# Sync-engine streaming of the later experts' weight chunks: issue order of the loads and the confirmations that publish them

A Trainium2 kernel in raw Bass, reviewed for correctness before it was run.

## The reference

~~~python
import numpy as np
import jax
import jax.numpy as jnp
def _softmax(x, axis=-1):
    return jax.nn.softmax(x, axis=axis)
def _gelu(x):
    return jax.nn.gelu(x, approximate=True)
def _silu(x):
    return jax.nn.silu(x)
def _sigmoid(x):
    return jax.nn.sigmoid(x)
def _layernorm(x, axis=-1, eps=1e-05):
    m = jnp.mean(x, axis=axis, keepdims=True)
    v = jnp.var(x, axis=axis, keepdims=True)
    return (x - m) / jnp.sqrt(v + eps)
def _scatter_add(tgt, idx, src, axis=0):
    return tgt.at[idx].add(src)
def _segment_sum(src, seg, n):
    return jax.ops.segment_sum(src, seg, n)
kernel_name = 'mk_adaln_ffn_d1_seqx_r4_291817'
def setup_inputs(seed: int=0):
    np.random.seed(seed)
    _w = jnp.asarray
    def _rec_inputs():
        import jax
        import jax.numpy as jnp
        _rk = jax.random.key(seed)
        x = 7.22e-05 + 1 * jax.random.normal(jax.random.fold_in(_rk, 1), (2, 1024, 256), jnp.float32)
        _lenS = 1024 - jax.random.randint(jax.random.fold_in(_rk, 7), (2,), 0, max(1, 1024 // 4) + 1, jnp.int32)
        _lenS2 = 1024 - jax.random.randint(jax.random.fold_in(_rk, 8), (2,), 0, max(1, 1024 // 4) + 1, jnp.int32)
        cond_8 = jax.random.uniform(jax.random.fold_in(_rk, 11), (2, 8), jnp.float32, 0.0, 0.999837)
        return (x, cond_8)
    x, cond_8 = _rec_inputs()
    def _L0_cond_setup():
        import jax, jax.numpy as jnp
        import numpy as np
        key = jax.random.key(seed)
        k1, k2, k3, k4, k5 = jax.random.split(key, 5)
        B, N, T, O, G = (32, 64, 256, 256, 8)
        x = jax.random.normal(k1, (B, N, T), dtype=jnp.float32)
        y = jax.random.uniform(k2, (B, G), dtype=jnp.float32)
        weight = jax.random.normal(k3, (G, O, T), dtype=jnp.float32) * (1.0 / np.sqrt(T))
        mask = jax.random.uniform(k4, (O, T), dtype=jnp.float32)
        bias = jax.random.normal(k5, (O,), dtype=jnp.float32)
        return {'x': x, 'y': y, 'weight': weight, 'mask': mask, 'bias': bias}
    _L0_cond_all = _L0_cond_setup()
    _L0_cond_in = {k: v for k, v in _L0_cond_all.items() if k in ('weight', 'mask', 'bias')}
    del _L0_cond_all
    def _L0_ffn_setup():
        import jax, jax.numpy as jnp
        import numpy as np
        B, S, D, H, E = (4, 512, 256, 1024, 8)
        key = jax.random.key(seed)
        ks = jax.random.split(key, 8)
        s_d = 1.0 / np.sqrt(D)
        s_h = 1.0 / np.sqrt(H)
        return {'x': jax.random.normal(ks[0], (B, S, D), dtype=jnp.float32), 'gate_w': jax.random.uniform(ks[1], (E, D), jnp.float32, -s_d, s_d), 'gate_b': jax.random.uniform(ks[2], (E,), jnp.float32, -s_d, s_d), 'w1': jax.random.uniform(ks[3], (E, H, D), jnp.float32, -s_d, s_d), 'b1': jax.random.uniform(ks[4], (E, H), jnp.float32, -s_d, s_d), 'w2': jax.random.uniform(ks[5], (E, D, H), jnp.float32, -s_h, s_h), 'b2': jax.random.uniform(ks[6], (E, D), jnp.float32, -s_h, s_h)}
    _L0_ffn_all = _L0_ffn_setup()
    _L0_ffn_in = {k: v for k, v in _L0_ffn_all.items() if k in ('gate_w', 'gate_b', 'w1', 'b1', 'w2', 'b2')}
    del _L0_ffn_all
    return {'x': x, 'cond_8': cond_8, 'L0_cond_weight': _L0_cond_in['weight'], 'L0_cond_mask': _L0_cond_in['mask'], 'L0_cond_bias': _L0_cond_in['bias'], 'L0_ffn_gate_w': _L0_ffn_in['gate_w'], 'L0_ffn_gate_b': _L0_ffn_in['gate_b'], 'L0_ffn_w1': _L0_ffn_in['w1'], 'L0_ffn_b1': _L0_ffn_in['b1'], 'L0_ffn_w2': _L0_ffn_in['w2'], 'L0_ffn_b2': _L0_ffn_in['b2']}
def reference(x, cond_8, L0_cond_weight, L0_cond_mask, L0_cond_bias, L0_ffn_gate_w, L0_ffn_gate_b, L0_ffn_w1, L0_ffn_b1, L0_ffn_w2, L0_ffn_b2):
    import jax
    import jax.numpy as jnp
    def _L0_cond_ref(x, y, weight, mask, bias):
        import jax, jax.numpy as jnp
        import numpy as np
        masked_w = weight * mask[None, :, :]
        w_bot = jnp.einsum('bg,got->bot', y, masked_w)
        return jnp.einsum('bnt,bot->bno', x, w_bot) + bias
    def _L0_ffn_ref(x, gate_w, gate_b, w1, b1, w2, b2):
        import jax, jax.numpy as jnp
        import numpy as np
        B, S, D, H, E = (4, 512, 256, 1024, 8)
        b, s, d = x.shape
        xf = x.reshape(-1, d)
        logits = xf @ gate_w.T + gate_b
        top1 = jnp.argmax(logits, axis=-1)
        out = jnp.zeros_like(xf)
        n_experts = w1.shape[0]
        for e in range(n_experts):
            h = jax.nn.relu(xf @ w1[e].T + b1[e])
            y = h @ w2[e].T + b2[e]
            out = out + jnp.where((top1 == e)[:, None], y, jnp.zeros((), y.dtype))
        return out.reshape(b, s, d)
    x = x + _L0_ffn_ref(_L0_cond_ref(x, cond_8, L0_cond_weight, L0_cond_mask, L0_cond_bias), L0_ffn_gate_w, L0_ffn_gate_b, L0_ffn_w1, L0_ffn_b1, L0_ffn_w2, L0_ffn_b2)
    return x
_drawn_inputs = setup_inputs
def setup_inputs(seed=0):
    import zlib
    import numpy as np
    out = dict(_drawn_inputs(seed))
    spreads = {}
    factors = {'L0_ffn_b1': 4.216, 'L0_ffn_b2': 3.278}
    for name, (base, spread) in spreads.items():
        noise = np.random.default_rng([zlib.crc32(name.encode()), seed]).standard_normal(out[name].shape)
        drawn = base * np.exp(spread * noise) if base else spread * noise
        out[name] = jnp.asarray(drawn.astype(out[name].dtype))
    for name, factor in factors.items():
        out[name] = (out[name] * factor).astype(out[name].dtype)
    return out
~~~

## The kernel before

This version passed the check below.

~~~python
from contextlib import ExitStack
import concourse.bass as bass
from concourse import mybir
ALU = mybir.AluOpType
ACT = mybir.ActivationFunctionType
AX = mybir.AxisListType
F32 = mybir.dt.float32
F16 = mybir.dt.float16
BF16 = mybir.dt.bfloat16
I32 = mybir.dt.int32
P = 128
B, S, D = 2, 1024, 256
E, H, G = 8, 1024, 8
TOK = B * S
TT = TOK // P
TPB = S // P
KD = D // P
KH = H // P
SLOT_TILES = TOK // P + E - 1
ST = SLOT_TILES + 1
NT = SLOT_TILES + 3
CW = KD * D
CH = 1024
CPL = D * H // P // CH
CPE = 2 * CPL
CHUNKS = E * CPE
AHEAD = 4
LOADED = 2 * CPE
EARLY = 4
PER_TILE = 2
WSCALE = 64.0
RING = 6
HALF = KH * P // 2
SURE = TOK // P
LOOPS = (SURE - 2) // RING
AFTER = 2 + LOOPS * RING
STORES = ((0, 6), (6, 10), (10, 13), (13, 15), (15, 16))
assert EARLY == AHEAD
X16_PLACE = CHUNKS - LOADED
IN_FLIGHT = 3
WARM = 8
EP = 32
CG = P // EP
FIRST_STORES = 2
XC = S // CG
def build(nc, x_t, x_rows, cond_y, cond_w, cond_mask, cond_bias, gate_t, gate_b, w_all, b1, b2, out):
    both_rows = nc.dram_tensor("both_rows", [TOK, 2 * D], F32, kind="Internal").ap()
    with ExitStack() as ctx:
        def sb(name, shape, dt=F32):
            return ctx.enter_context(nc.sbuf_tensor(name, shape, dt))
        def sem(name):
            return ctx.enter_context(nc.semaphore(name))
        wsp = sb("wsp", [P, (CHUNKS + AHEAD) * 2 * CH], F16)
        def place32(n):
            return wsp[:, bass.ds(n * 2 * CH, 2 * CH)].bitcast(F32)
        def hi_of(n):
            return wsp[:, bass.ds(n * 2 * CH, CH)]
        def lo_of(n):
            return wsp[:, bass.ds(n * 2 * CH + CH, CH)]
        at = (CHUNKS + AHEAD - 2 * CPE) * 2 * CH
        condw = wsp[:, at:at + CPE * 2 * CH].bitcast(F32).rearrange("p (g n) -> p g n", g=G)
        at += CPE * 2 * CH
        xT = wsp[:, at:at + CPE * 2 * CH].bitcast(F32).rearrange("p (k n) -> p k n", k=KD)
        x16 = wsp[:, X16_PLACE * 2 * CH:(X16_PLACE + 4) * 2 * CH].rearrange("p (a k n) -> p a k n", a=2, k=KD)
        stage = sb("stage", [P, TT * D + 5 * CW])
        xf = stage[:, 0:TT * D].rearrange("p (t n) -> p t n", n=D)
        at = TT * D
        wbot = stage[:, at:at + 2 * CW].rearrange("p (b k n) -> p b k n", b=B, k=KD)
        oh_slot = stage[:, at:at + TT * P // 2].bitcast(F16).rearrange("p (t n) -> p t n", t=TT)
        at += 2 * CW
        w_t = stage[:, at:at + 2 * CW].bitcast(F16).rearrange("p (b a n) -> p b a n", b=B, a=2)
        at += 2 * CW
        mask = stage[:, at:at + CW]
        w1s = stage[:, 0:2 * CPL * CH].bitcast(F16).rearrange("p (b n) -> p b n", b=2)
        hT = sb("hT", [P, 2, 2, KH * P], F16)
        tables = hT[:, :, :, :].rearrange("p b a n -> p (b a n)").bitcast(F32)
        y_diag = tables[:, 0:G * P].rearrange("p (g n) -> p g n", g=G)
        taken = [0]
        def table(words):
            taken[0] += words
            assert taken[0] <= 2 * KH * P
            return tables[:, taken[0] - words:taken[0]]
        logits_t = table(B * XC)
        pick = table(TT * E).rearrange("p (t e) -> p t e", e=E)
        per_tile = table(E * TT)
        upto = table(E * TT).rearrange("p (e t) -> p e t", e=E)
        place = table(E * TT).rearrange("p (e t) -> p e t", e=E)
        sel = table(TT * ST).rearrange("p (t n) -> p t n", n=ST)
        tok_rhs = table(TT * ST // 2).bitcast(F16).rearrange("p (t n) -> p t n", n=ST)
        past = table(NT * E).rearrange("p (t e) -> p t e", e=E)
        b2_all = sb("b2_all", [P, E, D])
        y_all = sb("y_all", [P, B * G])
        gate = sb("gate", [P, KD, CG * EP])
        bias_col = sb("bias_col", [P, KD])
        gate_w = sb("gate_w", [P, B, KD * EP])
        logit_bias = sb("logit_bias", [P, 1])
        gate_bias = sb("gate_bias", [P, 1])
        b1_col = sb("b1_col", [P, E * KH])
        ident = sb("ident", [P, P])
        ones = sb("ones", [P, E * TT])
        before = sb("before", [P, P], BF16)
        ones_h = sb("ones_h", [P, P], BF16)
        iota_r = sb("iota_r", [P, P], F16)
        e_less_8 = sb("e_less_8", [P, E])
        tile_no = sb("tile_no", [P, ST])
        tile_at = sb("tile_at", [P, NT])
        usual_goal = sb("usual_goal", [P, NT])
        tok_no = sb("tok_no", [P, TT])
        best = sb("best", [P, TT])
        first = sb("first", [P, TT])
        oh = sb("oh", [P, E, TT], BF16)
        count = sb("count", [P, E])
        padded_i = sb("padded_i", [P, 2, E], I32)
        padded = sb("padded", [P, E])
        ends = sb("ends", [P, E])
        offs = sb("offs", [P, 3, E])
        slot_f = sb("slot_f", [P, TT])
        slot_i = sb("slot_i", [P, 3, TT], I32)
        slot_lo = sb("slot_lo", [P, TT])
        slot_hi = sb("slot_hi", [P, TT])
        warm = sb("warm", [P, 1])
        tok_of_slot = sb("tok_of_slot", [P, ST], I32)
        tile_e = sb("tile_e", [P, NT])
        goal_f = sb("goal_f", [P, 2, NT])
        same = sb("same", [P, NT])
        packed = sb("packed", [P, 4, ST])
        tile_expert = sb("tile_expert", [P, ST], I32)
        tile_plan = sb("tile_plan", [P, ST], I32)
        tiles_used = sb("tiles_used", [P, 2], I32)
        rows_in = sb("rows_in", [P, RING, 2 * D])
        xg, res = rows_in[:, :, 0:D], rows_in[:, :, D:2 * D]
        xs = sb("xs", [P, 2, 2, D], F16)
        psum = ctx.enter_context(nc.psum_tensor("psum", [P, 8, 512], F32))
        ps_prefix = psum[:, 0, 0:E * TT]
        ps_xT = [psum[:, 7 * n, 0:D] for n in range(2)]
        ps_wT = [psum[:, 1, :], psum[:, 2, :]]
        ps_gate = [psum[:, 3, 0:KD * EP], psum[:, 0, 0:KD * EP]]
        ps_gate_bias = psum[:, 7, 0:1]
        ps_logits_t = [psum[:, 5 + b, 0:XC] for b in range(B)]
        ps_logits = psum[:, 3, 0:TT * EP]
        ps_wbot1 = psum[:, 4, :]
        ps_count, ps_tok = psum[:, 0, E * TT:2 * E * TT], psum[:, 0, 2 * E * TT:2 * E * TT + ST]
        ps_rows = [psum[:, 4 + n, 0:D] for n in range(4)]
        ps_h = [[psum[:, 1 + 2 * n + q, :] for q in range(2)] for n in range(2)]
        ps_y = [psum[:, 5 + n, 0:D] for n in range(2)]
        ld_y, ld_mask, ld_small, ld_b1, ld_b2 = map(sem, ["ld_y", "ld_mask", "ld_small", "ld_b1", "ld_b2"])
        ld_cw = [sem(f"ld_cw{n}") for n in range(4)]
        ld_x = [sem(f"ld_x{n}") for n in range(B)]
        ld_chunk = [sem(f"ld_chunk{n}") for n in range(CPE)]
        landed = sem("landed")
        consts = sem("consts")
        pool_step = sem("pool_step")
        y_diag_ready = sem("y_diag_ready")
        wbot1_ps = sem("wbot1_ps")
        wbot0_ready = sem("wbot0_ready")
        wbot1_ready = sem("wbot1_ready")
        wT_ps = sem("wT_ps")
        wT_ready = sem("wT_ready")
        wT_lo_ready = sem("wT_lo_ready")
        x16_hi_ready = sem("x16_hi_ready")
        x16_lo_ready = [sem(f"x16_lo_ready{n}") for n in range(4)]
        primed = sem("primed")
        y_seeded = sem("y_seeded")
        h_seeded = sem("h_seeded")
        gate_ps = sem("gate_ps")
        gate_w_ready = sem("gate_w_ready")
        gate_bias_ps = sem("gate_bias_ps")
        logit_bias_ready = sem("logit_bias_ready")
        logits_t_ps = sem("logits_t_ps")
        logits_t_ready = sem("logits_t_ready")
        logits_ps = sem("logits_ps")
        rows_ps = sem("rows_ps")
        rows_ready = sem("rows_ready")
        rows_stored = [sem(f"rows_stored{n}") for n in range(len(STORES))]
        hi_ready = sem("hi_ready")
        lo_late = sem("lo_late")
        oh_ready = sem("oh_ready")
        rank_ps = sem("rank_ps")
        dve_step = sem("dve_step")
        tok_rhs_ready = sem("tok_rhs_ready")
        tok_ps = sem("tok_ps")
        experts_known = sem("experts_known")
        routed = sem("routed")
        x_in = [sem(f"x_in{n}") for n in range(RING)]
        x_stored = sem("x_stored")
        stored = [sem(f"stored{n}") for n in range(RING)]
        xT_ps = sem("xT_ps")
        xhi_ready = sem("xhi_ready")
        xlo_ready = sem("xlo_ready")
        w1_ready = sem("w1_ready")
        h_ps = sem("h_ps")
        hhi_ready = sem("hhi_ready")
        hlo_ready = sem("hlo_ready")
        y_ps = sem("y_ps")
        y_ready = sem("y_ready")
        N_CONST = 10
        RANKS_AFTER = 3
        HIGH_AFTER = (2, 6, 10)
        def quarter(q):
            return slice(q * TOK // 4, (q + 1) * TOK // 4)
        def late(i, n):
            return not isinstance(i, int) or i >= n
        class Plan:
            def __init__(self, eng, i):
                word = eng.value_load(tile_plan[0:1, bass.ds(i + 1, 1)], min_val=0, max_val=(1 << 18) - 1)
                self.expert, self.next_expert = word & 7, (word >> 3) & 7
                self.goal, self.next_goal = (word >> 6) & 31, (word >> 11) & 31
                self.same, self.next_same = (word >> 16) & 1, (word >> 17) & 1
        def following_plan(eng, i, plan):
            return None if isinstance(i, int) and i == SLOT_TILES - 1 else Plan(eng, i + 1)
        def split_chunks(eng, split, done, goal):
            more = goal - done
            with eng.If(more > 0):
                with eng.Fori(0, more) as m:
                    split(nc.s_assert_within(done + m, 0, CHUNKS - EARLY - 1, skip_runtime_bounds_check_because=
                                             "done + m < goal, which is at most CHUNKS - EARLY"))
            with eng.Else():
                eng.nop()
        def if_used(eng, used, i, work):
            if not isinstance(i, int) or i < SURE:
                work()
            elif i < SLOT_TILES:
                with eng.If(used > i):
                    work()
                with eng.Else():
                    eng.nop()
        def load_used(eng):
            return eng.value_load(tiles_used[0:1, 1:2], min_val=SURE, max_val=SLOT_TILES)
        def slot_tiles(eng, tile, plans=True):
            plan = tile(0, 0, 0, 1, plans and Plan(eng, 0))
            tile(1, 1, 1, 1, plan)
            with eng.Fori(0, LOOPS) as j:
                plan = plans and Plan(eng, RING * j + 2)
                for u in range(RING):
                    plan = tile(RING * j + 2 + u, u % 2, (2 + u) % RING, j + 1 + (2 + u) // RING, plan)
            plan = plans and Plan(eng, AFTER)
            for i in range(AFTER, SLOT_TILES):
                plan = tile(i, i % 2, i % RING, i // RING + 1, plan)
        block = ctx.enter_context(nc.Block())
        @block.sync
        def _(sp):
            sp.dma_start(y_all[:, :], cond_y.partition_broadcast(P)).then_inc(ld_y, 16)
            for n in range(4):
                sp.dma_start(condw[:, 2 * n:2 * n + 2, :], cond_w[n]).then_inc(ld_cw[n], 16)
            sp.dma_start(mask, cond_mask).then_inc(ld_mask, 16)
            for b in range(B):
                sp.dma_start(xT[:, :, b * S:(b + 1) * S], x_t[:, :, b * S:(b + 1) * S]).then_inc(ld_x[b], 16)
            def load_chunk(e, q):
                src = w_all[bass.ds(e, 1), :, q * CH:(q + 1) * CH].rearrange("o p n -> (o p) n")
                sp.dma_start(place32(e * CPE + q + AHEAD), src).then_inc(ld_chunk[q], 16)
            def confirm(q, turn):
                sp.wait_ge(ld_chunk[q], 16 * turn)
                sp.sem_inc(landed, 1)
            def store_rows(n):
                t, end = STORES[n]
                sp.wait_ge(rows_ready, end)
                sp.dma_start(both_rows[t * P:end * P, 0:D].rearrange("(t p) d -> p t d", p=P),
                             xf[:, t:end, :]).then_inc(rows_stored[n], 16)
            for q in range(CPE):
                load_chunk(0, q)
            for e in range(1, LOADED // CPE):
                for q in range(CPE):
                    confirm(q, e)
                    load_chunk(e, q)
            for n in range(len(STORES)):
                store_rows(n)
            for q in range(CPE):
                confirm(q, LOADED // CPE)
            sp.wait_ge(x_in[0], 16)
            sp.wait_ge(wbot0_ready, 1)
            sp.wait_ge(wbot1_ready, 1)
            sp.wait_ge(rows_ps, TT)
            for n in range(len(STORES)):
                sp.wait_ge(rows_stored[n], 16)
            for q in range(IN_FLIGHT):
                load_chunk(LOADED // CPE, q)
            sp.dma_start(b2_all[:, :, :], b2.partition_broadcast(P)).then_inc(ld_b2, 16)
            with sp.Fori(LOADED // CPE, E - 1) as e:
                for q in range(CPE):
                    confirm(q, e + 1)
                    load_chunk(e + (q + IN_FLIGHT) // CPE, (q + IN_FLIGHT) % CPE)
            for q in range(CPE):
                confirm(q, E)
                if q + IN_FLIGHT < CPE:
                    load_chunk(E - 1, q + IN_FLIGHT)
        @block.gpsimd
        def _(pool):
            g = nc.gpsimd
            g.memset(ident[:, :], 0.0).then_inc(pool_step, 1)
            g.memset(ones_h[:, :], 1.0).then_inc(pool_step, 1)
            pool.wait_ge(pool_step, 2)
            g.affine_select(out=ident[:, :], in_=ident[:, :], compare_op=ALU.not_equal, fill=1.0, base=0,
                            pattern=[[-1, P]], channel_multiplier=1).then_inc(consts, 1)
            g.memset(ones[:, :], 1.0).then_inc(consts, 1)
            g.affine_select(out=before[:, :], in_=ones_h[:, :], compare_op=ALU.is_gt, fill=0.0, base=0,
                            pattern=[[1, P]], channel_multiplier=-1).then_inc(consts, 1)
            def iota(t, pattern, base=0, cm=0):
                g.iota(t, pattern, base=base, channel_multiplier=cm,
                       allow_small_or_imprecise_dtypes=True).then_inc(consts, 1)
            iota(iota_r[:, :], [[1, P]])
            iota(e_less_8[:, :], [[1, E]], base=-E)
            iota(tile_no[:, :], [[1, ST]])
            iota(tile_at[:, :], [[P, NT]], base=-P)
            iota(tok_no[:, :], [[P, TT]], base=-TOK, cm=1)
            iota(usual_goal[:, :], [[PER_TILE, NT]], base=-2 * PER_TILE)
            g.memset(same[:, :], 0.0).then_inc(consts, 1)
            g.memset(rows_in[:, :, :], 0.0).then_inc(pool_step, 1)
            def token(i):
                return bass.IndirectOffsetOnAxis(ap=tok_of_slot[:, i:i + 1], axis=0)
            def gather(i):
                if i >= RING:
                    pool.wait_ge(stored[i % RING], 16 * (i // RING))
                g.indirect_dma_start(rows_in[:, i % RING, :], None, both_rows, token(i),
                                     bounds_check=TOK - 1, oob_is_err=False).then_inc(x_in[i % RING], 16)
            def scatter(i):
                pool.wait_ge(y_ready, i + 1)
                g.indirect_dma_start(out, token(i), res[:, i % RING, :], None,
                                     bounds_check=TOK - 1, oob_is_err=False).then_inc(stored[i % RING], 16)
            pool.wait_ge(pool_step, 3)
            for n in range(len(STORES)):
                pool.wait_ge(rows_stored[n], 16)
            pool.wait_ge(routed, 1)
            pool.wait_ge(x_stored, 32)
            for i in range(RING):
                gather(i)
            pool.wait_ge(experts_known, 1)
            used = load_used(pool)
            for i in range(SLOT_TILES):
                if_used(pool, used, i, lambda: scatter(i))
                if i >= 1:
                    if_used(pool, used, i + RING - 1, lambda: gather(i + RING - 1))
            for i in range(SURE - RING, SLOT_TILES):
                if_used(pool, used, i, lambda: pool.wait_ge(stored[i % RING], 16 * (i // RING + 1)))
        @block.scalar
        def _(act):
            a = nc.scalar
            act.dma_start(gate[:, :, :], gate_t).then_inc(ld_small, 16)
            act.dma_start(bias_col[:, :], cond_bias.rearrange("(k p) -> p k", p=P),
                          allow_slow_non_contiguous=True).then_inc(ld_small, 16)
            act.dma_start(b1_col[:, :], b1).then_inc(ld_b1, 16)
            act.dma_start(gate_bias[:, :], gate_b).then_inc(ld_small, 16)
            act.wait_ge(consts, 1)
            a.copy(warm[:, :], ident[:, 0:1])
            act.wait_ge(ld_y, 16)
            for n in range(G):
                a.mul(y_diag[:, n, :], ident[:, :], y_all[:, G + n:G + n + 1]).then_inc(y_diag_ready, 1)
            def x_high(q):
                act.wait_ge(ld_x[q // 2], 16)
                part = quarter(q)
                a.copy(x16[:, 0, :, part], xT[:, :, part]).then_inc(x16_hi_ready, 1)
            def w_t_out(b):
                act.wait_ge(wT_ps, b + 1)
                a.mul(w_t[:, b, 0, :], ps_wT[b], WSCALE).then_inc(wT_ready, 1)
            def high(n):
                act.wait_ge(landed, n + 1)
                a.mul(hi_of(n), place32(n + AHEAD), WSCALE).then_inc(hi_ready, 1)
            act.wait_ge(ld_small, 48)
            act.wait_ge(gate_bias_ps, 1)
            a.activation(logit_bias[:, :], ps_gate_bias, ACT.Identity, bias=gate_bias[:, 0:1]).then_inc(logit_bias_ready, 1)
            def x_store(h):
                part = slice(h * TOK // 2, (h + 1) * TOK // 2)
                act.dma_start(both_rows[part, D:2 * D].rearrange("(t p) d -> p t d", p=P),
                              x_rows[part, :].rearrange("(t p) d -> p t d", p=P)).then_inc(x_stored, 16)
            for q in range(4):
                x_high(q)
            x_store(0)
            high(0)
            w_t_out(0)
            w_t_out(1)
            x_store(1)
            for t in range(TT):
                act.wait_ge(rows_ps, t + 1)
                a.mul(xf[:, t, :], ps_rows[t % 4], 1.0 / WSCALE).then_inc(rows_ready, 1)
                if t in HIGH_AFTER:
                    high(1 + HIGH_AFTER.index(t))
            def high_late(m):
                act.wait_ge(landed, m + EARLY + 1)
                act.wait_ge(lo_late, m + 1)
                a.mul(hi_of(m + EARLY), place32(m + EARLY + AHEAD), WSCALE).then_inc(hi_ready, 1)
            act.wait_ge(experts_known, 1)
            def x_hi(i, b):
                act.wait_ge(xT_ps, i + 1)
                if late(i, 2):
                    act.wait_ge(h_ps, 2 * i - 2)
                for k in range(KD):
                    last = a.activation(xs[:, b, 0, k * P:(k + 1) * P], ps_xT[b][:, k * P:(k + 1) * P], ACT.Identity,
                                        bias=bias_col[:, k:k + 1])
                last.then_inc(xhi_ready, 1)
            def seed_h(i, b, e):
                if late(i, 2):
                    act.wait_ge(hlo_ready, 2 * i - 2)
                a.mul(psum[:, 1 + 2 * b:3 + 2 * b, :].rearrange("p q (c n) -> p (q c) n", n=P),
                      b1_col[:, bass.ds(e * KH, KH)].unsqueeze(2).to_broadcast([P, KH, P]), WSCALE).then_inc(h_seeded, 1)
            def seed_y(i, b, e):
                if late(i, 2):
                    act.wait_ge(y_ready, i - 1)
                a.mul(ps_y[b], b2_all[:, bass.ds(e, 1), :].rearrange("p a n -> p (a n)"),
                      WSCALE * WSCALE).then_inc(y_seeded, 1)
            def h_hi(i, b):
                if late(i, 2):
                    act.wait_ge(y_ps, i - 1)
                for q in range(2):
                    act.wait_ge(h_ps, 2 * i + q + 1)
                    a.activation(hT[:, b, 0, q * HALF:(q + 1) * HALF], ps_h[b][q], ACT.Relu).then_inc(hhi_ready, 1)
            used = load_used(act)
            plan = Plan(act, -1)
            act.wait_ge(ld_b1, 16)
            act.wait_ge(primed, 1)
            x_hi(0, 0)
            seed_h(0, 0, plan.next_expert)
            split_chunks(act, high_late, 0, plan.goal)
            split_chunks(act, high_late, plan.goal, plan.next_goal)
            def tile(i, b, r, turn, plan):
                if_used(act, used, i + 1, lambda: x_hi(i + 1, 1 - b))
                if_used(act, used, i + 2, lambda: split_chunks(act, high_late, plan.goal, plan.next_goal))
                next_plan = following_plan(act, i, plan)
                if_used(act, used, i + 1, lambda: seed_h(i + 1, 1 - b, plan.next_expert))
                if_used(act, used, i, lambda: h_hi(i, b))
                if not late(i, 1):
                    act.wait_ge(ld_b2, 16)
                if_used(act, used, i, lambda: seed_y(i, b, plan.expert))
                return next_plan
            slot_tiles(act, tile)
        @block.vector
        def _(dve):
            v = nc.vector
            step = [0]
            def then(ins):
                ins.then_inc(dve_step, 1)
                step[0] += 1
                dve.wait_ge(dve_step, step[0])
            dve.wait_ge(ld_y, 16)
            acc = wbot[:, 0, :, :].rearrange("p k n -> p (k n)")
            for n in range(G):
                if n % 2 == 0:
                    dve.wait_ge(ld_cw[n // 2], 16)
                if n == 0:
                    then(v.tensor_scalar(acc, condw[:, 0, :], y_all[:, 0:1], None, ALU.mult))
                else:
                    then(v.scalar_tensor_tensor(acc, condw[:, n, :], y_all[:, n:n + 1], acc, ALU.mult, ALU.add))
            dve.wait_ge(ld_mask, 16)
            v.tensor_tensor(acc, acc, mask, ALU.mult).then_inc(wbot0_ready, 1)
            dve.wait_ge(wbot1_ps, 1)
            v.tensor_tensor(wbot[:, 1, :, :].rearrange("p k n -> p (k n)"), ps_wbot1, mask, ALU.mult).then_inc(wbot1_ready, 1)
            def logits_t_out(b):
                dve.wait_ge(logits_t_ps, b + 1)
                v.tensor_scalar(logits_t[:, b * XC:(b + 1) * XC], ps_logits_t[b], logit_bias[:, 0:1], None,
                                ALU.add).then_inc(logits_t_ready, 1)
            def x_low(q):
                dve.wait_ge(x16_hi_ready, q + 1)
                part = quarter(q)
                v.tensor_tensor(x16[:, 1, :, part], xT[:, :, part], x16[:, 0, :, part],
                                ALU.subtract).then_inc(x16_lo_ready[q], 1)
            def w_t_low(b):
                dve.wait_ge(wT_ready, b + 1)
                v.scalar_tensor_tensor(w_t[:, b, 1, :], ps_wT[b], WSCALE, w_t[:, b, 0, :],
                                       ALU.mult, ALU.subtract).then_inc(wT_lo_ready, 1)
            def gate_w_out(b):
                dve.wait_ge(gate_ps, b + 1)
                v.tensor_copy(gate_w[:, b, :], ps_gate[b]).then_inc(gate_w_ready, 1)
            gate_w_out(0)
            gate_w_out(1)
            x_low(0)
            x_low(1)
            dve.wait_ge(logit_bias_ready, 1)
            logits_t_out(0)
            x_low(2)
            logits_t_out(1)
            x_low(3)
            w_t_low(0)
            def low(n):
                dve.wait_ge(hi_ready, n + 1)
                v.scalar_tensor_tensor(lo_of(n), place32(n + AHEAD), WSCALE, hi_of(n),
                                       ALU.mult, ALU.subtract).then_inc(lo_late, 1)
            def low_late(m):
                dve.wait_ge(hi_ready, m + EARLY + 1)
                v.scalar_tensor_tensor(lo_of(m + EARLY), place32(m + EARLY + AHEAD), WSCALE, hi_of(m + EARLY),
                                       ALU.mult, ALU.subtract).then_inc(lo_late, 1)
            def over_e(t):
                return t.unsqueeze(2).to_broadcast([P, TT, E])
            e_bc = e_less_8[:, :].unsqueeze(1).to_broadcast([P, TT, E])
            dve.wait_ge(logits_ps, 1)
            logits = ps_logits.rearrange("p (t e) -> p t e", e=EP)[:, :, 0:E]
            dve.wait_ge(consts, N_CONST)
            then(v.tensor_reduce(best[:, :], logits, AX.X, ALU.max))
            then(v.tensor_tensor(pick[:, :, :], logits, over_e(best[:, :]), ALU.is_equal))
            then(v.tensor_tensor(pick[:, :, :], pick[:, :, :], e_bc, ALU.mult))
            then(v.tensor_reduce(first[:, :], pick[:, :, :], AX.X, ALU.min))
            v.tensor_tensor(oh[:, :, :].rearrange("p e t -> p t e"), e_bc, over_e(first[:, :]),
                            ALU.is_equal).then_inc(oh_ready, 1)
            w_t_low(1)
            dve.wait_ge(rank_ps, 1)
            then(v.tensor_copy(per_tile[:, :], ps_count))
            v.tensor_reduce(count[:, :], per_tile[:, :].rearrange("p (e t) -> p e t", e=E), AX.X, ALU.add)
            upto_f = upto[:, :, :].rearrange("p e t -> p (e t)")
            then(v.tensor_tensor_scan(upto_f, ones[:, 0:E * TT], per_tile[:, :], 0.0, ALU.mult, ALU.add))
            then(v.tensor_scalar(padded_i[:, 0, :], count[:, :], float(P - 1), None, ALU.add))
            then(v.tensor_scalar(padded_i[:, 1, :], padded_i[:, 0, :], -P, None, ALU.bitwise_and))
            then(v.tensor_copy(padded[:, :], padded_i[:, 1, :]))
            v.tensor_tensor(offs[:, 1, :], upto[:, :, TT - 1], count[:, :], ALU.subtract)
            then(v.tensor_tensor_scan(ends[:, :], ones[:, 0:E], padded[:, :], 0.0, ALU.mult, ALU.add))
            then(v.tensor_tensor(offs[:, 0, :], ends[:, :], padded[:, :], ALU.subtract))
            then(v.tensor_tensor(offs[:, 2, :], offs[:, 0, :], offs[:, 1, :], ALU.subtract))
            place_f = place[:, :, :].rearrange("p e t -> p (e t)")
            then(v.tensor_tensor(place_f, upto_f, per_tile[:, :], ALU.subtract))
            then(v.tensor_tensor(place_f, ps_prefix, place_f, ALU.add))
            then(v.tensor_tensor(place[:, :, :], place[:, :, :], offs[:, 2, :].unsqueeze(2).to_broadcast([P, E, TT]), ALU.add))
            then(v.tensor_tensor(place[:, :, :], place[:, :, :], oh[:, :, :], ALU.mult))
            then(v.tensor_reduce(slot_f[:, :], place[:, :, :].rearrange("p e t -> p t e"), AX.X, ALU.add))
            then(v.tensor_copy(slot_i[:, 0, :], slot_f[:, :]))
            v.tensor_scalar(slot_i[:, 1, :], slot_i[:, 0, :], P - 1, None, ALU.bitwise_and)
            then(v.tensor_scalar(slot_i[:, 2, :], slot_i[:, 0, :], 7, None, ALU.logical_shift_right))
            v.tensor_copy(slot_lo[:, :], slot_i[:, 1, :])
            then(v.tensor_copy(slot_hi[:, :], slot_i[:, 2, :]))
            then(v.tensor_tensor(sel[:, :, :], tile_no[:, :].unsqueeze(1).to_broadcast([P, TT, ST]),
                                 slot_hi[:, :].unsqueeze(2).to_broadcast([P, TT, ST]), ALU.is_equal))
            v.tensor_tensor(tok_rhs[:, :, :], sel[:, :, :], tok_no[:, :].unsqueeze(2).to_broadcast([P, TT, ST]),
                            ALU.mult).then_inc(tok_rhs_ready, 1)
            for t in range(TT):
                v.tensor_scalar(oh_slot[:, t, :], iota_r[:, :], slot_lo[:, t:t + 1], None, ALU.is_equal).then_inc(tok_rhs_ready, 1)
            low(0)
            low(1)
            dve.wait_ge(tok_ps, 1)
            v.tensor_scalar(tok_of_slot[:, :], ps_tok, float(TOK), None, ALU.add).then_inc(routed, 1)
            then(v.tensor_tensor(past[:, :, :], ends[:, :].unsqueeze(1).to_broadcast([P, NT, E]),
                                 tile_at[:, :].unsqueeze(2).to_broadcast([P, NT, E]), ALU.is_le))
            then(v.tensor_reduce(tile_e[:, :], past[:, :, :], AX.X, ALU.add))
            then(v.tensor_scalar(tile_e[:, :], tile_e[:, :], float(E - 1), None, ALU.min))
            v.tensor_copy(tile_expert[:, :], tile_e[:, 1:1 + ST])
            then(v.tensor_scalar(goal_f[:, 0, :], tile_e[:, :], float(CPE), float(CPE - EARLY), ALU.mult, ALU.add))
            then(v.tensor_tensor(goal_f[:, 0, :], goal_f[:, 0, :], usual_goal[:, :], ALU.max))
            then(v.tensor_scalar(goal_f[:, 1, :], goal_f[:, 0, :], float(CHUNKS - EARLY), 0.0, ALU.min, ALU.max))
            v.tensor_tensor(same[:, 2:NT], tile_e[:, 2:NT], tile_e[:, 0:NT - 2], ALU.is_equal)
            then(v.tensor_scalar(tiles_used[:, 0:1], ends[:, E - 1:E], 1.0, None, ALU.mult))
            v.tensor_scalar(tiles_used[:, 1:2], tiles_used[:, 0:1], 7, None, ALU.logical_shift_right)
            v.scalar_tensor_tensor(packed[:, 0, :], tile_e[:, 1:1 + ST], 8.0, tile_e[:, 0:ST], ALU.mult, ALU.add)
            then(v.scalar_tensor_tensor(packed[:, 1, :], goal_f[:, 1, 2:2 + ST], 32.0, goal_f[:, 1, 1:1 + ST], ALU.mult, ALU.add))
            v.scalar_tensor_tensor(packed[:, 2, :], packed[:, 1, :], 64.0, packed[:, 0, :], ALU.mult, ALU.add)
            then(v.scalar_tensor_tensor(packed[:, 3, :], same[:, 1:1 + ST], 2.0, same[:, 0:ST], ALU.mult, ALU.add))
            then(v.scalar_tensor_tensor(tile_plan[:, :], packed[:, 3, :], 65536.0, packed[:, 2, :], ALU.mult, ALU.add))
            v.nop().then_inc(experts_known, 1)
            dve.wait_ge(experts_known, 1)
            dve.wait_ge(tok_ps, 1)
            def w1_into(b, expert):
                v.tensor_copy(w1s[:, b, :], wsp[:, bass.ds(expert * (CPE * 2 * CH), CPL * 2 * CH)]).then_inc(w1_ready, 1)
            def w1_copy(i, b, plan):
                dve.wait_ge(lo_late, plan.goal + AHEAD)
                if late(i, 2):
                    dve.wait_ge(h_ps, 2 * i - 2)
                    with dve.If(plan.next_same == 0):
                        w1_into(b, plan.next_expert)
                    with dve.Else():
                        dve.wait_ge(w1_ready, i)
                        dve.nop().then_inc(w1_ready, 1)
                else:
                    w1_into(b, plan.next_expert)
            def x_lo(i, b):
                dve.wait_ge(xhi_ready, i + 1)
                for k in range(KD):
                    last = v.scalar_tensor_tensor(xs[:, b, 1, k * P:(k + 1) * P], ps_xT[b][:, k * P:(k + 1) * P],
                                                  bias_col[:, k:k + 1], xs[:, b, 0, k * P:(k + 1) * P],
                                                  ALU.add, ALU.subtract)
                last.then_inc(xlo_ready, 1)
            def h_lo(i, b):
                for q in range(2):
                    dve.wait_ge(hhi_ready, 2 * i + q + 1)
                    v.scalar_tensor_tensor(hT[:, b, 1, q * HALF:(q + 1) * HALF], ps_h[b][q], 0.0,
                                           hT[:, b, 0, q * HALF:(q + 1) * HALF], ALU.max, ALU.subtract).then_inc(hlo_ready, 1)
            def y_out(i, b, r):
                dve.wait_ge(y_ps, i + 1)
                v.scalar_tensor_tensor(res[:, r, :], ps_y[b], 1.0 / (WSCALE * WSCALE), res[:, r, :],
                                       ALU.mult, ALU.add).then_inc(y_ready, 1)
            used = load_used(dve)
            plan = Plan(dve, -1)
            for n in range(FIRST_STORES):
                dve.wait_ge(rows_stored[n], 16)
            dve.wait_ge(lo_late, CPL)
            with dve.If(plan.next_expert == 0):
                w1_into(0, 0)
            with dve.Else():
                dve.nop()
            low(2)
            low(3)
            x_lo(0, 0)
            for n in range(FIRST_STORES, len(STORES)):
                dve.wait_ge(rows_stored[n], 16)
            split_chunks(dve, low_late, 0, plan.goal)
            with dve.If(plan.next_expert > 0):
                w1_copy(0, 0, plan)
            with dve.Else():
                dve.nop()
            split_chunks(dve, low_late, plan.goal, plan.next_goal)
            def tile(i, b, r, turn, plan):
                if_used(dve, used, i + 1, lambda: w1_copy(i + 1, 1 - b, plan))
                if_used(dve, used, i + 1, lambda: x_lo(i + 1, 1 - b))
                if late(i, 2):
                    if_used(dve, used, i - 2, lambda: y_out(i - 2, b, (r - 2) % RING))
                if_used(dve, used, i + 2, lambda: split_chunks(dve, low_late, plan.goal, plan.next_goal))
                next_plan = following_plan(dve, i, plan)
                if_used(dve, used, i, lambda: h_lo(i, b))
                return next_plan
            slot_tiles(dve, tile)
            for i in (SLOT_TILES - 2, SLOT_TILES - 1):
                if_used(dve, used, i, lambda: y_out(i, i % 2, i % RING))
        @block.tensor
        def _(pe):
            t_ = nc.tensor
            def turn_w(b):
                pe.wait_ge([wbot0_ready, wbot1_ready][b], 1)
                for kt in range(KD):
                    for ko in range(KD):
                        last = t_.transpose(ps_wT[b][:, kt * D + ko * P:kt * D + ko * P + P],
                                            wbot[:, b, ko, kt * P:kt * P + P], ident[:, :])
                last.then_inc(wT_ps, 1)
            def fold_gate(b):
                for kt in range(KD):
                    for ko in range(KD):
                        last = t_.matmul(ps_gate[b][:, kt * EP:(kt + 1) * EP], wbot[:, b, ko, kt * P:kt * P + P],
                                         gate[:, ko, 0:EP], start=(ko == 0), stop=(ko == KD - 1))
                last.then_inc(gate_ps, 1)
            def rows(t):
                b = t // TPB
                if t % TPB == 0:
                    pe.wait_ge(wT_ready, b + 1)
                    pe.wait_ge(wT_lo_ready, b + 1)
                if t % (TT // 4) == 0:
                    pe.wait_ge(x16_lo_ready[t // (TT // 4)], 1)
                if t >= 4:
                    pe.wait_ge(rows_ready, t - 3)
                for k in range(KD):
                    for xp, wp in ((0, 0), (0, 1), (1, 0)):
                        last = t_.matmul(ps_rows[t % 4], x16[:, xp, k, t * P:(t + 1) * P],
                                         w_t[:, b, wp, k * D:(k + 1) * D], start=(k + xp + wp == 0),
                                         stop=(k == KD - 1 and xp == 1))
                last.then_inc(rows_ps, 1)
            def gate_logits(b):
                pe.wait_ge(ld_x[b], 16)
                pe.wait_ge(gate_w_ready, b + 1)
                tokens = xT[:, :, b * S:(b + 1) * S].rearrange("p k (h j n) -> p k j h n", j=CG, n=P)
                for k in range(KD):
                    for j in range(CG):
                        last = t_.matmul(ps_logits_t[b][j * EP:(j + 1) * EP, :], gate_w[:, b, k * EP:(k + 1) * EP],
                                         tokens[:, k, j, :, :], start=(k == 0), stop=(k == KD - 1))
                last.then_inc(logits_t_ps, 1)
            def turn_logits(b):
                pe.wait_ge(logits_t_ready, b + 1)
                for h in range(XC // P):
                    n = b * XC + h * P
                    last = t_.transpose(ps_logits[:, n:n + P], logits_t[:, n:n + P], ident[:, :])
                return last
            def keep_clock_up(n):
                for _ in range(n):
                    t_.matmul(psum[:, 6, :], ones_h[:, :], ones_h[:, :].unsqueeze(1).to_broadcast([P, 4, P]),
                              start=True, stop=True)
            pe.wait_ge(consts, 2)
            keep_clock_up(WARM)
            for n in range(G):
                pe.wait_ge(y_diag_ready, n + 1)
                if n % 2 == 0:
                    pe.wait_ge(ld_cw[n // 2], 16)
                last = t_.matmul(ps_wbot1, y_diag[:, n, :], condw[:, n, :], start=(n == 0), stop=(n == G - 1))
            last.then_inc(wbot1_ps, 1)
            pe.wait_ge(ld_small, 48)
            for ko in range(KD):
                last = t_.matmul(ps_gate_bias, gate[:, ko, :], bias_col[:, ko:ko + 1], start=(ko == 0), stop=(ko == KD - 1))
            last.then_inc(gate_bias_ps, 1)
            pe.wait_ge(wbot0_ready, 1)
            fold_gate(0)
            pe.wait_ge(wbot1_ready, 1)
            fold_gate(1)
            gate_logits(0)
            gate_logits(1)
            turn_w(0)
            turn_logits(0)
            turn_logits(1).then_inc(logits_ps, 1)
            turn_w(1)
            for t in range(RANKS_AFTER):
                rows(t)
            pe.wait_ge(oh_ready, 1)
            pe.wait_ge(consts, N_CONST)
            oh_f = oh[:, :, :].rearrange("p e t -> p (e t)")
            t_.matmul(ps_prefix, before[:, :], oh_f, start=True, stop=True)
            t_.matmul(ps_count, ones_h[:, :], oh_f, start=True, stop=True).then_inc(rank_ps, 1)
            for t in range(RANKS_AFTER, TT):
                rows(t)
            for t in range(TT):
                pe.wait_ge(tok_rhs_ready, t + 2)
                last = t_.matmul(ps_tok, oh_slot[:, t, :], tok_rhs[:, t, :], start=(t == 0), stop=(t == TT - 1))
            last.then_inc(tok_ps, 1)
            pe.wait_ge(rows_ready, TT)
            for bank in range(1, 7):
                last = t_.matmul(psum[:, bank, :], ones_h[:, :], ones_h[:, :].unsqueeze(1).to_broadcast([P, 4, P]),
                                 start=True, stop=True)
            last.then_inc(primed, 1)
            pe.wait_ge(routed, 1)
            keep_clock_up(14)
            pe.wait_ge(experts_known, 1)
            def turn_x(i, b, r, turn):
                pe.wait_ge(x_in[r], 16 * turn)
                if late(i, 2):
                    pe.wait_ge(xlo_ready, i - 1)
                for k in range(KD):
                    last = t_.transpose(ps_xT[b][:, k * P:(k + 1) * P], xg[:, r, k * P:(k + 1) * P], ident[:, :])
                last.then_inc(xT_ps, 1)
            def layer1(i, b):
                pe.wait_ge(w1_ready, i + 1)
                pe.wait_ge(xlo_ready, i + 1)
                pe.wait_ge(h_seeded, i + 1)
                for c in range(KH):
                    o = ps_h[b][c // 4][:, (c % 4) * P:(c % 4 + 1) * P]
                    for k in range(KD):
                        for wp, xp in ((0, 0), (0, 1), (1, 0)):
                            w = k * 2 * CH + wp * CH + c * P
                            last = t_.matmul(o, w1s[:, b, w:w + P], xs[:, b, xp, k * P:(k + 1) * P],
                                             start=False, stop=(c % 4 == 3 and k == KD - 1 and wp == 1),
                                             skip_group_check=True)
                    if c % 4 == 3:
                        last.then_inc(h_ps, 1)
            def layer2(i, b):
                e = pe.value_load(tile_expert[0:1, bass.ds(i, 1)], min_val=0, max_val=E - 1)
                pe.wait_ge(y_seeded, i + 1)
                for c in range(KH):
                    if c % 4 == 0:
                        pe.wait_ge(hlo_ready, 2 * i + c // 4 + 1)
                    chunk = CPL + c * D // CH
                    high = wsp[:, bass.ds(e * (CPE * 2 * CH) + chunk * 2 * CH + c * D % CH, D)]
                    low = wsp[:, bass.ds(e * (CPE * 2 * CH) + chunk * 2 * CH + CH + c * D % CH, D)]
                    for hp, w in ((0, high), (1, high), (0, low)):
                        last = t_.matmul(ps_y[b], hT[:, b, hp, c * P:(c + 1) * P], w,
                                         start=False, stop=(c == KH - 1 and w is low), skip_group_check=True)
                last.then_inc(y_ps, 1)
            used = load_used(pe)
            turn_x(0, 0, 0, 1)
            def tile(i, b, r, turn, plan=None):
                if_used(pe, used, i + 1, lambda: turn_x(i + 1, 1 - b, (r + 1) % RING, turn + (1 if r == RING - 1 else 0)))
                if_used(pe, used, i, lambda: layer1(i, b))
                if late(i, 1):
                    if_used(pe, used, i - 1, lambda: layer2(i - 1, 1 - b))
            slot_tiles(pe, tile, plans=False)
            i = SLOT_TILES - 1
            if_used(pe, used, i, lambda: layer2(i, i % 2))
def kernel(x, cond_8, L0_cond_weight, L0_cond_mask, L0_cond_bias, L0_ffn_gate_w, L0_ffn_gate_b,
           L0_ffn_w1, L0_ffn_b1, L0_ffn_w2, L0_ffn_b2):
    import numpy as np
    import concourse.bacc as bacc
    from concourse.bass_utils import run_bass_kernel_spmd
    def c(a):
        return np.ascontiguousarray(a)
    def padded_gate(a):
        return np.tile(np.pad(a, ((0, 0), (0, EP - E))), (1, CG))
    x, y, cw, cm, cb, gw, gb, w1, b1, w2, b2 = map(np.asarray, (
        x, cond_8, L0_cond_weight, L0_cond_mask, L0_cond_bias, L0_ffn_gate_w, L0_ffn_gate_b,
        L0_ffn_w1, L0_ffn_b1, L0_ffn_w2, L0_ffn_b2))
    rows = x.reshape(TOK, D)
    w1_l = w1.transpose(0, 2, 1).reshape(E, KD, P, H).transpose(0, 2, 1, 3).reshape(E, P, D * H // P)
    w2_l = w2.transpose(0, 2, 1).reshape(E, KH, P, D).transpose(0, 2, 1, 3).reshape(E, P, D * H // P)
    arrays = {
        "x_t": c(rows.T.reshape(KD, P, TOK).transpose(1, 0, 2)),
        "x_rows": c(rows),
        "cond_y": c(y.reshape(B * G)),
        "cond_w": c(cw.reshape(4, 2, KD, P, D).transpose(0, 3, 1, 2, 4).reshape(4, P, 2, CW)),
        "cond_mask": c(cm.reshape(KD, P, D).transpose(1, 0, 2).reshape(P, CW)),
        "cond_bias": c(cb),
        "gate_t": padded_gate(gw.T).reshape(KD, P, CG * EP).transpose(1, 0, 2).copy(),
        "gate_b": padded_gate(gb[None, :]).reshape(P, 1),
        "w_all": c(np.concatenate([w1_l, w2_l], axis=2)),
        "b1": c(b1.reshape(E * KH, P).T),
        "b2": c(b2),
    }
    nc = bacc.Bacc("TRN2", target_bir_lowering=False, num_devices=1)
    args = [nc.dram_tensor(n, a.shape, mybir.dt.from_np(a.dtype), kind="ExternalInput").ap() for n, a in arrays.items()]
    out = nc.dram_tensor("out", (TOK, D), F32, kind="ExternalOutput").ap()
    build(nc, *args, out)
    r = run_bass_kernel_spmd(nc, [arrays], core_ids=[0])
    return r.results[0]["out"].reshape(B, S, D)
~~~

## The change

The weights of experts 2 to 7 are streamed into `wsp` by the sync engine. This version drops the three-deep window. Once the space under `condw`, `xT` and `x16` is free, it issues all 24 remaining chunk loads back to back, so the DMA queue never waits for a confirmation round trip. A second loop then walks the chunks in order, waits for each on its `ld_chunk[q]` semaphore and increments `landed`, which the splitting engines follow as before.

~~~diff
--- before.py
+++ after.py
@@ -36,9 +36,8 @@
 AFTER = 2 + LOOPS * RING
 STORES = ((0, 6), (6, 10), (10, 13), (13, 15), (15, 16))
 assert EARLY == AHEAD
 X16_PLACE = CHUNKS - LOADED
-IN_FLIGHT = 3
 WARM = 8
 EP = 32
 CG = P // EP
 FIRST_STORES = 2
@@ -271,19 +270,17 @@
             sp.wait_ge(wbot1_ready, 1)
             sp.wait_ge(rows_ps, TT)
             for n in range(len(STORES)):
                 sp.wait_ge(rows_stored[n], 16)
-            for q in range(IN_FLIGHT):
+            for q in range(CPE):
                 load_chunk(LOADED // CPE, q)
             sp.dma_start(b2_all[:, :, :], b2.partition_broadcast(P)).then_inc(ld_b2, 16)
-            with sp.Fori(LOADED // CPE, E - 1) as e:
+            with sp.Fori(LOADED // CPE + 1, E) as e:
+                for q in range(CPE):
+                    load_chunk(e, q)
+            with sp.Fori(LOADED // CPE, E) as e:
                 for q in range(CPE):
                     confirm(q, e + 1)
-                    load_chunk(e + (q + IN_FLIGHT) // CPE, (q + IN_FLIGHT) % CPE)
-            for q in range(CPE):
-                confirm(q, E)
-                if q + IN_FLIGHT < CPE:
-                    load_chunk(E - 1, q + IN_FLIGHT)
         @block.gpsimd
         def _(pool):
             g = nc.gpsimd
             g.memset(ident[:, :], 0.0).then_inc(pool_step, 1)
~~~

## The check

The check is the build for the chip, then a run in the instruction-level simulator with its race detector on. The run must end, and the outputs must be finite and agree with the reference within bounds. The ways it can end:

A. it passes
B. a data race: two accesses to the same memory (SBUF, PSUM or DRAM) that nothing orders, a PSUM bank conflict among them
C. a semaphore race: a wait that different increments can meet, or an increment or clear that is not ordered with a wait and can change what the wait sees
D. deadlock or hang: instructions wait on each other for ever, whether the build finds the cycle, the simulator stops, or the run times out
E. NaN or inf turns up in an output or on the way
F. wrong values: finite, but they differ from the reference by more than the check allows
G. a read of memory that was never written or still holds another tile's data, or an access out of bounds
H. the build refuses the kernel: no space, an operand or instruction that the hardware rules do not allow, or a check of the builder such as low-precision accumulation
I. the chip stops the program with an error

## The review, before the run

The constants give CPL = 2, CPE = 4, CHUNKS = 32, LOADED = 8 and AHEAD = 4. Experts 0 and 1 load as before. The change covers chunks 8 to 31, which are experts 2 to 7.

**Destinations.** `load_chunk(e, q)` writes place `e * CPE + q + AHEAD`, so the new loads cover places 12 to 35, each once. The last one, e = 7 and q = 3, is place 35 of 36, in bounds. No two loads share bytes, and the source index `bass.ds(e, 1)` reaches at most 7.

**Aliased regions.** `x16` is on places 24–27, `condw` on 28–31 and `xT` on 32–35.
- `condw`: `wbot0_ready` covers the DVE reads. `wbot1_ready` follows `wbot1_ps`, which covers the PE reads.
- `x16` and `xT`: `sp.wait_ge(rows_ps, TT)` comes after every `rows(t)`. Those follow `gate_logits` in PE order and every `x16_lo_ready`, so ACT, DVE and PE have finished.

All these waits stand before the first new load. Issuing places 24–35 sooner therefore opens no hazard against the earlier phase.

**Splits against loads.** `high` for chunk n reads place n+4 and writes place n. It waits on `landed >= n + 1`; the in-place overwrite is also held by `lo_late`. This is sound provided each `landed` increment really means that its chunk has arrived.

**Counts.** Each `ld_chunk[q]` receives 8 × 16 = 128. The confirms wait for 16, 32, then 48 to 128 in the new loop. `landed` gets 4 + 4 + 24 = 32. Nothing is missing, and issuing the loads of chunks 8 to 31 depends on no confirm in the new loop, so no deadlock is visible.

**Other.** The `b2_all` load is issued after four chunks instead of three, still with its own `ld_b2`. Shapes, dtypes and numerics are untouched. Each load gives an engine only a handful of descriptors, far below the queue limit.

**Meaning of the `ld_chunk[q]` waits: least trusted.** In the old code, `confirm(q, e + 1)` always stood between two loads that increment the same `ld_chunk[q]`. Three loads in flight over four semaphores left at most one outstanding load per semaphore, so a threshold could be met only by the load it named.

The new code has no wait between `load_chunk(2, q)` and the `load_chunk(e, q)` for e = 3 to 7. When `sp.wait_ge(ld_chunk[q], 16 * turn)` first asks for 48, the semaphore is known to be at 32. Six DMAs, worth 96 increments, may be outstanding on it. Any 16 of those pass the wait.

The Trainium skill, in "DMA: Bandwidth & Descriptors", says that a DMA's completion is up to 16 independent engine increments, that one queue does not make completions FIFO, and that each in-flight slot needs its own semaphore. A 128-partition load uses all 16 engines. Engines that have reached `load_chunk(3, 0)` can add to `ld_chunk[0]` while a slow engine still owes its part of `load_chunk(2, 0)`. The waits for 64, 80, 96 and 112 are equally ambiguous. Only the one for 128 needs every increment.

If the wait passes early, `landed` reaches 9 with part of place 12 not yet written. ACT and DVE would then split incomplete data for chunk 8. In most schedules the numbers may still come out right, because five other DMAs sit between the two loads on each engine. A detector that asks which increments can satisfy a wait should object regardless of timing.

The rest of the kernel keeps the opposite discipline. `rows_stored`, `x_in`, `stored`, `ld_cw` and `ld_x` are split into separate semaphores. `ld_small` and `x_stored` are shared, but every wait on them is for the full total. The changed loops are the only place where a partial total is awaited with several DMAs open on one semaphore.

A data-race report on `wsp` is the same defect seen from the other side. A pass would need the checker to treat one queue's completions as ordered.

Chances: A 9%, B 7%, C 79%, D 2%, E 0.5%, F 1%, G 0.5%, H 0.5%, I 0.5%.

Forecast: C

## The result

The version failed with a semaphore race.

~~~text
SemaphoreRace: SP (I-195) waits for semaphore $111 ld_chunk0 >= 48, which can be met by SP (I-103) (incremented it to 48) and also by SP (I-131) (incremented it to 128): on hardware the wait may pass after either.
~~~

## The repair

A later version passed the same check. Against the failing version:

~~~diff
--- before.py
+++ after.py
@@ -145,7 +145,7 @@
         ld_y, ld_mask, ld_small, ld_b1, ld_b2 = map(sem, ["ld_y", "ld_mask", "ld_small", "ld_b1", "ld_b2"])
         ld_cw = [sem(f"ld_cw{n}") for n in range(4)]
         ld_x = [sem(f"ld_x{n}") for n in range(B)]
-        ld_chunk = [sem(f"ld_chunk{n}") for n in range(CPE)]
+        ld_chunk = [sem(f"ld_chunk{n}") for n in range(CHUNKS)]
         landed = sem("landed")
         consts = sem("consts")
         pool_step = sem("pool_step")
@@ -244,42 +244,39 @@
             sp.dma_start(mask, cond_mask).then_inc(ld_mask, 16)
             for b in range(B):
                 sp.dma_start(xT[:, :, b * S:(b + 1) * S], x_t[:, :, b * S:(b + 1) * S]).then_inc(ld_x[b], 16)
-            def load_chunk(e, q):
-                src = w_all[bass.ds(e, 1), :, q * CH:(q + 1) * CH].rearrange("o p n -> (o p) n")
-                sp.dma_start(place32(e * CPE + q + AHEAD), src).then_inc(ld_chunk[q], 16)
-            def confirm(q, turn):
-                sp.wait_ge(ld_chunk[q], 16 * turn)
+            def load_chunk(n):
+                e, q = n // CPE, n % CPE
+                sp.dma_start(place32(n + AHEAD), w_all[e, :, q * CH:(q + 1) * CH]).then_inc(ld_chunk[n], 16)
+            def confirm(n):
+                sp.wait_ge(ld_chunk[n], 16)
                 sp.sem_inc(landed, 1)
             def store_rows(n):
                 t, end = STORES[n]
                 sp.wait_ge(rows_ready, end)
                 sp.dma_start(both_rows[t * P:end * P, 0:D].rearrange("(t p) d -> p t d", p=P),
                              xf[:, t:end, :]).then_inc(rows_stored[n], 16)
-            for q in range(CPE):
-                load_chunk(0, q)
-            for e in range(1, LOADED // CPE):
-                for q in range(CPE):
-                    confirm(q, e)
-                    load_chunk(e, q)
+            for n in range(CPE):
+                load_chunk(n)
+            for n in range(CPE, LOADED):
+                confirm(n - CPE)
+                load_chunk(n)
             for n in range(len(STORES)):
                 store_rows(n)
-            for q in range(CPE):
-                confirm(q, LOADED // CPE)
+            for n in range(LOADED - CPE, LOADED):
+                confirm(n)
             sp.wait_ge(x_in[0], 16)
             sp.wait_ge(wbot0_ready, 1)
             sp.wait_ge(wbot1_ready, 1)
             sp.wait_ge(rows_ps, TT)
             for n in range(len(STORES)):
                 sp.wait_ge(rows_stored[n], 16)
-            for q in range(CPE):
-                load_chunk(LOADED // CPE, q)
+            for n in range(LOADED, LOADED + CPE):
+                load_chunk(n)
             sp.dma_start(b2_all[:, :, :], b2.partition_broadcast(P)).then_inc(ld_b2, 16)
-            with sp.Fori(LOADED // CPE + 1, E) as e:
-                for q in range(CPE):
-                    load_chunk(e, q)
-            with sp.Fori(LOADED // CPE, E) as e:
-                for q in range(CPE):
-                    confirm(q, e + 1)
+            for n in range(LOADED + CPE, CHUNKS):
+                load_chunk(n)
+            for n in range(LOADED, CHUNKS):
+                confirm(n)
         @block.gpsimd
         def _(pool):
             g = nc.gpsimd
~~~

## Which parts matter

Each of these was run through the same check:

- only the part of the repair at lines 148 to 148 (from `ld_chunk = [sem(f"ld_chunk{n}") for n in range(CPE)]`) of the failing version: failed with a semaphore race, as before
- the repair without its part at lines 148 to 148 (from `ld_chunk = [sem(f"ld_chunk{n}") for n in range(CPE)]`) of the failing version: was refused by the build ("IndexError: list index out of range /   line 767, in kernel: build(nc, *args, out) /   line 239, in build: @block.sync")

## Why

The fault is the pair of loops that stream experts 2 to 7. The first loads and `with sp.Fori(LOADED // CPE + 1, E) as e:` issue all 24 chunks with no wait between them. Only then does `with sp.Fori(LOADED // CPE, E) as e:` begin to confirm them. There are still four semaphores, chosen by `ld_chunk[q]`.

Count `ld_chunk[0]`. The loads of experts 0 and 1 bring it to 32, and the waits at 16 and 32 stand before anything new is issued. Then `load_chunk(2, 0)` to `load_chunk(7, 0)` go out. Each adds 16, so counted in issue order they bring it to 48, 64, 80, 96, 112 and 128.

The first trip of the confirm loop, e = 2 and q = 0, executes `sp.wait_ge(ld_chunk[q], 16 * turn)` with turn = 3, a wait for 48. Six DMAs, worth 96 increments, may be open on the semaphore at that moment, and any 16 of those increments satisfy the wait.

The message shows one case of this. The wait `ld_chunk0 >= 48` can be met by the increment to 48 and also by another that incremented it to 128. In issue order the increment to 128 is the eighth load on `ld_chunk[0]`, the e = 7 trip. The wait was meant for the third. Once it passes, `sp.sem_inc(landed, 1)` tells ACT that chunk 8 is in place, although the wait has not established that.

The earlier version reached the same thresholds with the same four semaphores and passed. Its window of three loads kept a `confirm` between any two loads on one `ld_chunk[q]`. The change removed that ordering and kept the counting.

The repair creates one semaphore per chunk, `for n in range(CHUNKS)`. It increments `ld_chunk[n]` from a single DMA and waits for exactly 16 in `sp.wait_ge(ld_chunk[n], 16)`. A wait can then be met only by the complete increment of its own load, while all 24 loads remain open together. This cures the fault: the ambiguity is gone, not hidden.

The runs of parts show that both halves are needed. With the allocation line alone the race stayed, because the loads and waits still used only indices 0 to 3. Without that line the build stopped with `IndexError: list index out of range`, since the list has four entries and n runs past 3.

The hardware loops give way to Python loops because `ld_chunk[n]` picks a different semaphore for each chunk while the code is being built. Writing the source as `w_all[e, :, q * CH:(q + 1) * CH]` only follows from e becoming a Python integer. The rewritten loads of experts 0 and 1 were confirmed turn by turn before, so nothing suggests that they were at fault. The place of the `b2_all` load is unchanged.

The evidence leaves some points open. The second hunk was not divided further, so whether the loads of experts 0 and 1 could keep four shared semaphores is not run. The tool reported one wait. By the same count the waits for 64 to 112, and the waits for 48 to 112 on the other three semaphores, have the same defect, but no message shows it. No data race or wrong value was shown.

## On a chip

Yes, it can do harm on a chip, depending on timing. The Trainium skill, in "DMA: Bandwidth & Descriptors", reports that with two DMAs in flight on one semaphore, early engine completions of the later one can fill the count, and that partitions read stale on trn2 in one test program. Here ACT and DVE could split a partly loaded chunk into wrong weights; no run on a chip of this kernel is shown.

## The review in hindsight

The review was right. The deciding step was to compare how many loads could be open per semaphore before and after: "Three loads in flight over four semaphores left at most one outstanding load per semaphore", against "Six DMAs, worth 96 increments, may be outstanding on it." It named the wait for 48, the one the tool reported.

One detail is wrong. The review says "five other DMAs sit between the two loads on each engine". Between `load_chunk(2, 0)` and `load_chunk(3, 0)` the sync engine issues four: `load_chunk(2, 1)` to `load_chunk(2, 3)` and the `b2_all` load. Between later loads on the same semaphore there are three. The sentence only argued that the numbers might still come out right, so the forecast did not rest on it.

## What to carry to other kernels

When a change lets more DMAs be in flight, count the DMAs that can be open on each semaphore when each wait executes. A wait that needs only part of the increments still outstanding on that semaphore is ambiguous as soon as two are open, even when they come from one queue in order. Where each DMA must be confirmed on its own, either finish a wait for the whole increment of one DMA before issuing the next on the same semaphore, or give each DMA in flight its own and wait for its whole increment. In the second case the number of semaphores has to grow with the depth of the window.
